# A change to a kernel

A Trainium2 kernel in raw Bass. Each change is traced through the code before it is run; then its result is given, and at the end why.

## The inputs

From the reference program:

~~~python
kernel_name = 'mk_gnn_resnorm_d2_gnn_r8_46cb7a'
~~~

The reference program's inputs, by name, type and shape:

~~~text
x: float32 [6250, 256]
src: int32 [106250]
dst: int32 [106250]
L0_gnn_hyperedge_attr: float32 [1250, 256]
L0_gnn_W: float32 [256, 256]
L0_gnn_att: float32 [1, 8, 64]
L1_gnn_W_gc: float32 [256, 256]
L1_gnn_b_gc: float32 [256]
L1_gnn_W_res: float32 [256, 256]
L1_gnn_b_res: float32 [256]
L1_gnn_Wg: float32 [256, 64]
L1_gnn_bg: float32 [64]
L1_gnn_w1: float32 [64, 256, 512]
L1_gnn_b1: float32 [64, 512]
L1_gnn_w2: float32 [64, 512, 256]
L1_gnn_b2: float32 [64, 256]
L1_gnn_gamma: float32 [256]
L1_gnn_beta: float32 [256]
~~~

## The kernel

This version passes the check below. Parts that the changes do not touch are left out, as marked.

~~~python
from contextlib import ExitStack
import concourse.bass as bass
from concourse import mybir
F32 = mybir.dt.float32
F16 = mybir.dt.float16
BF16 = mybir.dt.bfloat16
I32 = mybir.dt.int32
I16 = mybir.dt.int16
ALU = mybir.AluOpType
ACT = mybir.ActivationFunctionType
X = mybir.AxisListType.X
P = 128
NODES, FEAT = 6250, 256
NTILE = -(-NODES // P)
LAST = NODES - (NTILE - 1) * P
EDGES = 106250
# ... lines 17 to 21 left out
PAIR = 2 * P
NT = -(-2 * (EDGES // PAIR + NTILE) // 16) * 16
NTM = 4 * P
HEADS, CH = 8, 32
HYPER = 1250
# ... lines 27 to 32 left out
MT = (2 * NODES) // P + EXPERTS
ZCOLS = 7 * FEAT
assert MT % 7 == 0 and NT // 2 <= NTM
# ... lines 36 to 40 left out
assert 0 < EREST < P and P * NT < 2 * MIDDLE + 2048
# ... lines 42 to 67 left out
class EdgeScatter:
# ... lines 69 to 71 left out
    def on(self, pool):
        self.pool, self.bound = pool, pool.to_reg(P * NT - 1)
        return self
    def columns(self, first, last):
        for c in range(first, last):
# ... lines 77 to 79 left out
            self.pool.indirect_dma_start(self.table[:, :], bass.IndirectOffsetOnAxis(ap=self.slot[:, c:c + 1], axis=0),
                                         self.pay[:, c, :], None, bounds_check=self.bound,
# ... lines 82 to 90 left out
def phase_rank(nc, k):
    with ExitStack() as ctx:
        sb = lambda n, s, d: ctx.enter_context(nc.sbuf_tensor(n, s, d))
        ps = lambda n, s, d: ctx.enter_context(nc.psum_tensor(n, s, d))
        sem = k.sem
        key = sb("key", [P, 2, ECOL], I32)
        keyi = sb("keyi", [P, 2, ECOL], I32)
# ... lines 98 to 106 left out
        offi = sb("offi", [NTILE, ECOL], I32)
# ... lines 108 to 111 left out
        tilesi = sb("tilesi", [P, NTILE], I32)
# ... lines 113 to 118 left out
        tabi = sb("tabi", [P, 3, 4], I32)
        fill = sb("fill", [P, NT, 2], F32)
# ... lines 121 to 131 left out
        s_T = sem("column_totals_summed")
# ... lines 133 to 144 left out
        eqa = k.big1[:, :, :].rearrange("p i n -> p (i n)").bitcast(F16)[:, 0:EQA * ECOL].rearrange("p (b t) -> p b t", b=EQA)
        eq = [eqa[:, b, :] if b < EQA else eqb[:, b - EQA, :] for b in range(NTILE)]
        @block.sync
        def _(sp):
# ... lines 149 to 155 left out
            for j in range(3):
                sp.dma_start(k.tab[j, :].rearrange("(p t) -> p t", p=P), tabi[:, j, :]).then_inc(s_out, 16)
# ... lines 158 to 187 left out
        def _(act):
            act.wait_ge(s_const, 8)
            act.activation(upper16[:, :], k.upper[:, :], ACT.Copy).then_inc(s_u16, 1)
        @block.tensor
        def _(pe):
            pe.wait_ge(s_const, 8)
            pe.wait_ge(s_u16, 1)
            for j in range(2):
# ... lines 196 to 200 left out
                last.then_inc(s_T, 1)
# ... lines 202 to 217 left out
        def _(dve):
# ... lines 219 to 221 left out
            for j in range(2):
                o(dve.tensor_scalar(keyi[:, 1, :], key[:, j, :], 7, None, ALU.arith_shift_right))
                o(dve.tensor_copy(bucket[:, :], keyi[:, 1, :]))
                for b in range(NTILE):
                    dve.tensor_scalar(eq[b], bucket[:, :], float(b), None, ALU.is_equal).then_inc(s_eq, 1)
# ... lines 227 to 234 left out
                dve.wait_ge(s_T, j + 1)
# ... lines 236 to 269 left out
                o(dve.scalar_tensor_tensor(slot[:, :], keyi[:, 0, :], float(NT), keyi[:, 1, :], ALU.mult, ALU.add))
# ... lines 271 to 274 left out
                o(dve.tensor_tensor(cmp[:, :, :], ends[:, :].unsqueeze(1).to_broadcast([P, 4, NTILE]),
                                    tnum[:, :].unsqueeze(2).to_broadcast([P, 4, NTILE]), ALU.is_le))
# ... lines 277 to 282 left out
def phase_place(nc, k):
    with ExitStack() as ctx:
        sb = lambda n, s, d: ctx.enter_context(nc.sbuf_tensor(n, s, d))
# ... lines 286 to 295 left out
        oht = sb("onehot_tile", [P, RING, NT], F16)
# ... lines 297 to 300 left out
        HNT = NT // 2
# ... lines 302 to 307 left out
        s_mm = sem("projected")
        s_cp = sem("projection_copied")
        s_oh = sem("place_onehots_ready")
# ... lines 311 to 315 left out
        idle = k.idle
        block = ctx.enter_context(nc.Block())
        @block.sync
        def _(sp):
# ... lines 320 to 322 left out
            with sp.Fori(0, NTILE // 2) as i:
# ... lines 324 to 328 left out
            for c in range(HCH):
                t = NTILE + c
                rows = min(P, HYPER - c * P)
                sp.wait_ge(s_xfree, t + 1)
                sp.dma_start(xin[0:rows, t % 2, :], k.attr[c * P:c * P + rows, :]).then_inc(s_x[t % 2], 16)
                if rows < P:
                    sp.dma_start(xin[rows:rows + 1, t % 2, :], k.attr[HYPER - 1:HYPER, :]).then_inc(s_x[t % 2], 16)
# ... lines 336 to 344 left out
        def _(act):
            act.sem_inc(s_xfree, 2)
            act.sem_inc(s_cp, 2)
            def project(t, u, dst):
                act.wait_ge(s_tr, t + 1)
                act.activation(xT[:, u, :, :], pT[:, u, :, :], ACT.Copy).then_inc(s_xT, 1)
                act.wait_ge(s_mm, t + 1)
                act.sem_inc(idle["act"], 1)
                act.activation(dst, pX[:, u, 0:FEAT], ACT.Copy).then_inc(s_cp, 1)
            row = lambda t: k.big1[:, bass.ds(t, 1), :].rearrange("p a n -> p (a n)")
            with act.Fori(0, NTILE // 2) as i:
# ... lines 356 to 361 left out
            act.activation(bTs[:, 0:BANK], pC[0:HEADS, :], ACT.Copy, scale=-1.0).then_inc(s_bTs, 1)
            act.activation(bTs[:, BANK:2 * BANK], pX[0:HEADS, 0, :], ACT.Copy, scale=-1.0).then_inc(s_bTs, 1)
            act.activation(bTs[:, 2 * BANK:HCH * P], pX[0:HEADS, 1, 0:2 * P], ACT.Copy, scale=-1.0).then_inc(s_bTs, 1)
        @block.tensor
        def _(pe):
# ... lines 367 to 373 left out
            def place(n, r):
                pe.wait_ge(s_oh, n * 3 + 3)
# ... lines 376 to 381 left out
            def transpose(u, loaded):
                pe.wait_ge(s_x[u], loaded)
# ... lines 384 to 387 left out
            def project(t, u):
# ... lines 389 to 394 left out
                last.then_inc(s_mm, 1)
            with pe.Fori(0, NTILE // 2) as i:
# ... lines 397 to 416 left out
        def _(dve):
# ... lines 418 to 421 left out
            with dve.Fori(0, PLACED // RING) as i:
                for r in range(RING):
# ... lines 424 to 426 left out
                    at = lambda q: k.place[:, q, bass.ds(n, 1)]
                    e = k.pay1[:, bass.ds(n, 1), :].rearrange("p a b -> p (a b)")
                    for q in range(2):
                        dve.tensor_scalar(ohp[:, r, q, :], k.iota16[:, 0:P], at(0), e[:, q:q + 1], ALU.is_equal, ALU.mult).then_inc(s_oh, 1)
                    dve.tensor_scalar(oht[:, r, :], k.iota16[:, 0:NT], at(1), None, ALU.is_equal).then_inc(s_oh, 1)
            dve.wait_ge(s_w, 32)
            def logits(dst, rows, n, half):
                w = attb[:, :, half * CH:(half + 1) * CH].unsqueeze(1).to_broadcast([P, n, HEADS, CH])
                pv = prod[:, 0:n * FEAT].rearrange("p (i h c) -> p i h c", h=HEADS, c=CH)
                o(dve.tensor_tensor(pv, rows.rearrange("p i (h c) -> p i h c", c=CH), w, ALU.mult))
                o(dve.tensor_reduce(dst, pv, X, ALU.add))
            for r in range(NTILE // 7):
                dve.wait_ge(s_cp, 7 * r + 9)
                logits(k.a[:, 7 * r:7 * r + 7, :], k.big1[:, 7 * r:7 * r + 7, :], 7, 0)
# ... lines 441 to 447 left out
def phase_count(nc, k):
    with ExitStack() as ctx:
        sb = lambda n, s, d: ctx.enter_context(nc.sbuf_tensor(n, s, d))
        sem = k.sem
        Q, U = 4, 4
        edges = sb("edges", [P, NT, 2], F32)
        tab = sb("tabrow", [1, NTM], I32)
# ... lines 455 to 460 left out
        fill = sb("fillD", [P, NT, 2], F32)
        run = ctx.enter_context(nc.psum_tensor("running", [P, 3 * BANK], F32))
        s_in, loaded = k.inputs(32)
# ... lines 464 to 466 left out
        s_oh = sem("onehots_ready")
        s_mm = sem("counted")
# ... lines 469 to 477 left out
        idle = k.idle
        block = ctx.enter_context(nc.Block())
        @block.sync
        def _(sp):
            sp.dma_start(edges[:, :, :], k.SS.rearrange("(p t) c -> p t c", p=P)).then_inc(s_in, 16)
            sp.dma_start(tab[:, :], k.tab[0:1, :]).then_inc(s_in, 16)
            sp.wait_ge(s_z, 7)
            sp.dma_start(k.DS.rearrange("(p t) c -> p t c", p=P), fill[:, :, :]).then_inc(s_fill, 16)
            sp.wait_ge(s_in, loaded)
            sp.wait_ge(s_ed, 1)
            sp.dma_start(k.SS.rearrange("(p t) c -> p t c", p=P), edges[:, :, :]).then_inc(s_tot, 16)
            with sp.Fori(0, NT // Q) as i:
                for q in range(Q // 2):
                    bucket = sp.value_load(tab[0:1, bass.ds(i * (Q // 2) + q, 1)], min_val=0, max_val=NTILE)
# ... lines 492 to 514 left out
        def _(dve):
# ... lines 516 to 522 left out
            dve.wait_ge(s_in, loaded)
            dve.tensor_tensor(edges[:, :, :], edges[:, :, :], k.placed[:, :, :], ALU.add).then_inc(s_ed, 1)
            dve.wait_ge(s_ed, 1)
            with dve.Fori(0, NT // (U * Q)) as i:
                for u in range(U):
# ... lines 528 to 530 left out
                    for q in range(Q):
                        e = edges[:, bass.ds(n * Q + q, 1), :].rearrange("p a b -> p (a b)")
                        dve.tensor_scalar(ohn[:, u, q, :], k.iota16[:, 0:P], e[:, 0:1], None, ALU.is_equal).then_inc(s_oh, 1)
                        dve.tensor_scalar(ohe[:, u, q, :], k.iota16[:, :], e[:, 1:2], None, ALU.is_equal).then_inc(s_oh, 1)
        @block.tensor
        def _(pe):
# ... lines 537 to 539 left out
            last.then_inc(s_mm, 1)
            pe.wait_ge(s_mm, 1)
            pe.sem_inc(s_used, U)
            with pe.Fori(0, NT // (U * Q)) as i:
                for u in range(U):
                    n = i * U + u
                    for q in range(Q):
                        pe.wait_ge(s_oh, n * (2 * Q) + 2 * q + 2)
# ... lines 548 to 553 left out
                        last.then_inc(s_mm, 1)
                    pe.wait_ge(s_mm, n * Q + Q + 1)
                    pe.sem_inc(s_used, 1)
        @block.scalar
        def _(act):
            act.sem_inc(s_evac, 1)
            act.wait_ge(s_z, 7)
            act.wait_ge(s_in, loaded)
            def snapshot(b, u):
                ends = act.value_load(k.ends[0:1, bass.ds(b, 1)], min_val=1, max_val=NT)
                act.wait_ge(s_mm, ends + 1)
# ... lines 565 to 567 left out
                act.activation(snap[:, u, :], run[:, 0:HC], ACT.Copy, accum_out=k.degrun[:, bass.ds(b, 1)]).then_inc(s_snap, 1)
# ... lines 569 to 584 left out
            with act.Fori(1, NTILE // 2) as i:
# ... lines 586 to 600 left out
def phase_softmax(nc, k):
    with ExitStack() as ctx:
        sb = lambda n, s, d: ctx.enter_context(nc.sbuf_tensor(n, s, d))
# ... lines 604 to 636 left out
        idle = k.idle
# ... lines 638 to 640 left out
        def _(sp):
# ... lines 642 to 648 left out
            with sp.Fori(0, NTILE // 2 - 1) as i:
# ... lines 650 to 658 left out
        def _(dve):
# ... lines 660 to 678 left out
            def scale(i, u, g):
# ... lines 680 to 682 left out
                dve.tensor_tensor(xs[:, hs, :], row(k.big1, i)[:, g * HALF * CH:(g + 1) * HALF * CH].rearrange("p (h c) -> p h c", c=CH),
                                  rs[:, u, hs].unsqueeze(2).to_broadcast([P, HALF, CH]), ALU.mult).then_inc(s_xs, 1)
            def half(i, u, g, before, loaded):
# ... lines 686 to 693 left out
                if g == 0:
                    dve.wait_ge(s_lc[u], loaded)
# ... lines 696 to 705 left out
            def bucket(i, u, loaded):
                half(i, u, 0, True, loaded)
# ... lines 708 to 710 left out
            with dve.Fori(0, NTILE // 2) as i:
# ... lines 712 to 716 left out
            wide = dinv[:, :].unsqueeze(2).to_broadcast([P, NTILE, HEADS])
# ... lines 718 to 727 left out
        def _(act):
# ... lines 729 to 732 left out
            def split(i, u):
                act.activation(ai[:, u, :], row(a2, i), ACT.Copy).then_inc(s_ai, 1)
# ... lines 735 to 748 left out
            def keep(i, u):
                act.wait_ge(s_xs, i * 2 + 2)
                act.sem_inc(idle["act"], 1)
                act.activation(row(nt, i), ntop[:, u, :], ACT.Copy)
                act.activation(row(k.rD, i), rs[:, u, :], ACT.Copy).then_inc(s_kept, 1)
            def half(i, u, g, before, more):
                def ahead(j):
                    if g == 0:
                        lower(i, u, HALF + j, i * HEADS + j + 1)
                    elif more:
# ... lines 759 to 763 left out
                if g == 0 and more:
# ... lines 765 to 775 left out
            def bucket(i, u, before, more):
                half(i, u, 0, before, more)
                half(i, u, 1, before, more)
            split(0, 0)
            for h in range(HALF):
                lower(0, 0, h, None)
            bucket(0, 0, False, True)
            with act.Fori(0, NTILE // 2 - 1) as i:
                bucket(i * 2 + 1, 1, True, True)
                bucket(i * 2 + 2, 0, True, True)
            bucket(NTILE - 2, 1, True, True)
            bucket(NTILE - 1, 0, True, False)
            keep(NTILE - 1, 0)
        @block.tensor
        def _(pe):
            pe.wait_ge(s_z, 2)
            for g in range(2):
                for c, w in banks(0, HC):
                    last = pe.matmul(OE[:, g, c:c + w], Pb[:, 0, 0:P], Pb[:, 0, c:c + w], start=True, stop=True)
            last.then_inc(s_pm, 1)
            pe.wait_ge(s_pm, 1)
            pe.sem_inc(s_pm, 1)
            with pe.Fori(0, NTILE) as i:
                for g in range(2):
                    pe.wait_ge(s_xs, i * 2 + g + 1)
                    pe.sem_inc(idle["pe"], 1)
                    for c, w in banks(0, HYPER):
                        for j in range(HALF):
                            h = g * HALF + j
                            last = pe.matmul(OE[CH * j:CH * j + CH, g, c:c + w], xs[:, h, :], Pb[:, h, c:c + w],
                                             start=False, stop=True, skip_group_check=True)
                    last.then_inc(s_pm, 1)
def phase_messages_back(nc, k):
    with ExitStack() as ctx:
        sb = lambda n, s, d: ctx.enter_context(nc.sbuf_tensor(n, s, d))
        ps = lambda n, s, d: ctx.enter_context(nc.psum_tensor(n, s, d))
        sem = k.sem
        Q, B = 4, 4
        NI = NT // Q
        ROW = FEAT + HEADS
        Rl = sb("R_last", [P, HYPER], F32)
        binv = sb("binv", [P, HYPER], F32)
# ... lines 818 to 824 stand in the diff
        rest = sb("u_rest", [P, NTILE, 2 * HEADS], F32)
        uq = sb("uq", [P, 2, Q // 2, 3, 2 * HEADS], BF16)
        rows = sb("rowsS", [P, B, Q, ROW], F32)
        z = sb("zS", [P, Q, HEADS], F32)
        low = sb("lowS", [P, Q, HEADS], F32)
        w = sb("wS", [P, 2, Q, HEADS], F32)
        pO = ps("pO", [P, 2, Q, P], F32)
        pU = ps("pU", [P, 2, BANK], F32)
        pm = ps("pmS", [P, 2 * (Q // 2), BANK], F32)
        s_in, loaded = k.inputs(48)
        s_bc = sem("column_sums")
        s_sc = sem("oe_scaled")
        s_tp = sem("oe_transposed")
        s_oe = sem("oe_ready")
        s_tb = sem("hyperedge_rows_stored")
        s_z = sem("messages_zeroed")
        s_u3 = sem("u_parts_ready")
        s_idx = sem("source_idx_ready")
        s_oh = sem("source_oh_ready")
        s_g = [sem("hyperedge_rows_gathered%d" % b) for b in range(B)]
        s_T = sem("oh_transposed")
        s_Tc = sem("oh_transposes_copied")
        s_uq = sem("bucket_u_copied")
        s_U = sem("edge_u_summed")
        s_arg = sem("edge_exponents_ready")
        s_e = sem("edge_exps_ready")
        s_mul = sem("rows_weighted")
        s_mm = sem("messages_summed")
        s_add = sem("messages_kept")
        idle = k.idle
        block = ctx.enter_context(nc.Block())
        @block.sync
        def _(sp):
            sp.dma_start(Rl[:, :], k.total[:, 0:HYPER]).then_inc(s_in, 16)
            sp.dma_start(edges[:, :, :], k.SS.rearrange("(p t) c -> p t c", p=P)).then_inc(s_in, 16)
            sp.dma_start(tab[:, :], k.tab[2:3, :]).then_inc(s_in, 16)
            sp.wait_ge(s_oe, HCH // 2 + 1)
            sp.dma_start(k.OEB.rearrange("(c p) n -> p c n", p=P), oeb[:, :, :]).then_inc(s_tb, 16)
        @block.gpsimd
# ... lines 864 to 877 stand in the diff
            for c, n in banks(0, HYPER):
                last = pe.matmul(pm[:, c // BANK, 0:n], k.ones[:, :], Rl[:, c:c + n], start=True, stop=True)
            last.then_inc(s_bc, 1)
            pe.wait_ge(s_sc, 1)
            for r in range(HCH // 2):
                if r >= 2:
                    pe.wait_ge(s_oe, r)
                for c in range(2):
                    for g in range(2):
                        last = pe.transpose(pO[:, r % 2, 2 * c + g, :], k.oeT[:, g, (2 * r + c) * P:(2 * r + c + 1) * P],
                                            k.ident[:, :])
                last.then_inc(s_tp, 1)
            pe.wait_ge(s_oe, HCH // 2 + 1)
            def transpose(n, u):
                pe.wait_ge(s_oh, n + 1)
                pe.wait_ge(s_Tc, n + 1)
                pe.sem_inc(idle["pe"], 1)
                for q in range(Q):
                    last = pe.transpose(pO[:, u % 2, q, :], oh[:, u % B, q, :], k.ident[:, :])
                last.then_inc(s_T, 1)
            def edge_u(n, u):
                pe.wait_ge(s_Tc, n + 3)
                pe.wait_ge(s_uq, n * (Q // 2) + Q // 2)
                pe.wait_ge(s_arg, n + 1)
                pe.sem_inc(idle["pe"], 1)
                for q in range(Q):
                    for part in range(3):
                        last = pe.matmul(pU[:, u % 2, q * 2 * HEADS:(q + 1) * 2 * HEADS], ohT[:, u % 2, q, :],
                                         uq[:, u % 2, q // 2, part, :], start=(part == 0), stop=(part == 2))
                last.then_inc(s_U, 1)
            def sums(n, u):
                pe.wait_ge(s_mul, n + 1)
                pe.sem_inc(idle["pe"], 1)
                for q in range(Q):
                    g = q // 2
                    if q % 2 == 0:
                        pe.wait_ge(s_add, n * (Q // 2) + g + 1)
                        pe.sem_inc(idle["pe"], 1)
                    last = pe.matmul(pm[:, (u % 2) * (Q // 2) + g, 0:FEAT], oh[:, u % B, q, :], rows[:, u % B, q, 0:FEAT],
                                     start=(q % 2 == 0), stop=(q % 2 == 1))
                    if q % 2:
                        last.then_inc(s_mm, 1)
            transpose(0, 0)
            transpose(1, 1)
            edge_u(0, 0)
            def step(n, u, left):
                if left > 1:
                    edge_u(n + 1, u + 1)
                if left > 2:
                    transpose(n + 2, u + 2)
                sums(n, u)
            with pe.Fori(0, NI // B - 1) as i:
                for u in range(B):
                    step(i * B + u, u, B)
            for u in range(B):
                step(NI - B + u, u, B - u)
        @block.scalar
        def _(act):
            act.wait_ge(s_in, loaded)
            for r in range(HCH // 2):
                act.wait_ge(s_tp, r + 1)
                act.activation(oeb[:, 2 * r:2 * r + 2, 0:FEAT], pO[:, r % 2, :, :].rearrange("p (c g) n -> p c (g n)", c=2),
# ... lines 940 to 963 stand in the diff
                    copy(n + 2, u + 2)
            with act.Fori(0, NI // B - 1) as i:
                for u in range(B):
                    step(i * B + u, u, B)
            for u in range(B):
                step(NI - B + u, u, B - u)
        @block.vector
        def _(dve):
            o = k.order.on(dve)
            dve.sem_inc(s_U, 2)
            dve.sem_inc(s_arg, 2)
            dve.sem_inc(s_add, Q)
            o(dve.tensor_copy(u3[:, :, 0, :], k.u[:, :, :]))
            o(dve.tensor_tensor(rest[:, :, :], k.u[:, :, :], u3[:, :, 0, :], ALU.subtract))
            o(dve.tensor_copy(u3[:, :, 1, :], rest[:, :, :]))
            o(dve.tensor_tensor(rest[:, :, :], rest[:, :, :], u3[:, :, 1, :], ALU.subtract))
            o(dve.tensor_copy(u3[:, :, 2, :], rest[:, :, :]))
            dve.sem_inc(s_u3, 1)
            dve.memset(k.big1[:, :, :], 0.0).then_inc(s_z, 1)
            dve.wait_ge(s_bc, 1)
            for c, n in banks(0, HYPER):
                o(dve.tensor_scalar(binv[:, c:c + n], pm[:, c // BANK, 0:n], 1.0, None, ALU.max))
            o(dve.reciprocal(binv[:, :], binv[:, :]))
            o(dve.tensor_tensor(k.oeT[:, :, 0:HYPER], k.oeT[:, :, 0:HYPER],
                                binv[:, :].unsqueeze(1).to_broadcast([P, 2, HYPER]), ALU.mult))
            o(dve.tensor_copy(k.oeT[:, :, HYPER:HC], k.oeT[:, :, HYPER - 1:HYPER]))
            o(dve.memset(k.oeT[:, :, HC:], 0.0))
            dve.sem_inc(s_sc, 1)
# ... lines 992 to 1001 stand in the diff
                dve.wait_ge(s_U, n + 3)
                dve.wait_ge(s_g[u % B], gathered)
                dve.sem_inc(idle["dve"], 1)
                o(dve.scalar_tensor_tensor(low[:, :, :], b, 0.2, uu[:, :, HEADS:], ALU.mult, ALU.add))
                o(dve.tensor_tensor(z[:, :, :], b, uu[:, :, 0:HEADS], ALU.add))
                o(dve.tensor_tensor(z[:, :, :], z[:, :, :], low[:, :, :], ALU.max))
                dve.tensor_scalar(z[:, :, :], z[:, :, :], 0.0, None, ALU.min).then_inc(s_arg, 1)
            def weigh(n, u):
# ... lines 1010 to 1043 stand in the diff
                                k.rD[:, :, :].unsqueeze(3).to_broadcast([P, NTILE, HEADS, CH]), ALU.mult))
def phase_first_norm(nc, k):
    with ExitStack() as ctx:
        sb = lambda n, s, d: ctx.enter_context(nc.sbuf_tensor(n, s, d))
        sem = k.sem
        K = 7
        xc = sb("xc", [P, 2, K, FEAT], F32)
        sq = sb("sq", [P, 2, K, FEAT], F32)
        mean = sb("mean", [P, NTILE], F32)
        var = sb("var", [P, NTILE], F32)
        dsq = sb("dsq", [P, NTILE], F32)
        s_x = [sem("xc_loaded0"), sem("xc_loaded1")]
        s_z = sem("xc_zeroed")
        s_used = sem("xc_used")
        s_v = sem("variance_ready")
        s_sd = sem("deviation_ready")
        s_h = sem("h_ready")
        s_st = [sem("h_stored0"), sem("h_stored1")]
        block = ctx.enter_context(nc.Block())
        @block.sync
        def _(sp):
            for r in range(NTILE // K):
                u = r % 2
                if r < 2:
                    sp.wait_ge(s_z, 1)
                else:
                    sp.wait_ge(s_used, r - 1)
                full = K if r < NTILE // K - 1 else K - 1
                sp.dma_start(xc[:, u, 0:full, :], k.x[r * K * P:(r * K + full) * P, :].rearrange("(i p) n -> p i n", p=P)).then_inc(s_x[u], 16)
                if full < K:
                    sp.dma_start(xc[0:LAST, u, full, :], k.x[(NTILE - 1) * P:NODES, :]).then_inc(s_x[u], 16)
            for r in range(NTILE // K):
                sp.wait_ge(s_h, r + 1)
                sp.dma_start(k.H[r * K * P:(r + 1) * K * P, :].rearrange("(i p) n -> p i n", p=P), sq[:, r % 2, :, :]).then_inc(s_st[r % 2], 16)
            sp.wait_ge(s_st[0], 64)
            sp.wait_ge(s_st[1], 48)
        @block.scalar
        def _(act):
            act.wait_ge(s_v, 1)
# ... lines 1083 to 1085 left out
        def _(dve):
# ... lines 1087 to 1089 left out
            bc = lambda t, r: t[:, r * K:(r + 1) * K].unsqueeze(2).to_broadcast([P, K, FEAT])
            for r in range(NTILE // K):
                y = k.big1[:, r * K:(r + 1) * K, :]
# ... lines 1093 to 1106 left out
            for r in range(NTILE // K):
                y = k.big1[:, r * K:(r + 1) * K, :]
# ... lines 1109 to 1112 left out
def phase_gather(nc, k):
    with ExitStack() as ctx:
        sb = lambda n, s, d: ctx.enter_context(nc.sbuf_tensor(n, s, d))
        ps = lambda n, s, d: ctx.enter_context(nc.psum_tensor(n, s, d))
        sem = k.sem
        Q, B = 4, 4
        edges = sb("edgesT", [P, NT, 2], F32)
        tab = sb("tabrowT", [1, NTM], I32)
        idx = sb("idx", [P, NT], I32)
        oh = sb("ohT", [P, B, Q, P], F32)
        rows = sb("rows", [P, B, Q, FEAT + 1], F32)
# ... lines 1124 to 1127 left out
        s_in, loaded = k.inputs(32)
        s_m0 = sem("m_zeroed")
        s_idx = sem("idx_ready")
        s_oh = sem("oh_ready")
        s_g = [sem("rows_gathered%d" % b) for b in range(B)]
        s_mm = sem("rows_summed")
        s_add = sem("m_added")
        idle = k.idle
        block = ctx.enter_context(nc.Block())
        NI = NT // Q
        @block.sync
        def _(sp):
            sp.dma_start(edges[:, :, :], k.DS.rearrange("(p t) c -> p t c", p=P)).then_inc(s_in, 16)
            sp.dma_start(tab[:, :], k.tab[1:2, :]).then_inc(s_in, 16)
# ... lines 1142 to 1147 left out
        def _(pool):
            bound = pool.to_reg(NTILE * P - 1)
            pool.wait_ge(s_idx, 1)
            for n in range(NI):
                if n >= B:
                    pool.wait_ge(s_mm, (n - B) * (Q // 2) + Q // 2)
                for q in range(Q):
                    pool.indirect_dma_start(rows[:, n % B, q, 0:FEAT], None, k.H[:, :],
                                            bass.IndirectOffsetOnAxis(ap=idx[:, n * Q + q:n * Q + q + 1], axis=0),
                                            bounds_check=bound).then_inc(s_g[n % B], 16)
        @block.tensor
        def _(pe):
            with pe.Fori(0, NI // B) as i:
                for u in range(B):
                    n = i * B + u
                    pe.wait_ge(s_oh, n + 1)
                    pe.wait_ge(s_g[u], i * (16 * Q) + 16 * Q)
                    pe.sem_inc(idle["pe"], 1)
                    for q in range(Q):
# ... lines 1167 to 1170 left out
                        last = pe.matmul(pm[:, (u % 2) * (Q // 2) + g, 0:FEAT + 1], oh[:, u, q, :], rows[:, u, q, :],
                                         start=(q % 2 == 0), stop=(q % 2 == 1))
                        if q % 2:
                            last.then_inc(s_mm, 1)
        @block.vector
        def _(dve):
            dve.sem_inc(s_add, Q)
            dve.memset(rows[:, :, :, FEAT:], 1.0).then_inc(s_m0, 1)
            dve.memset(zero[:, :], 0.0).then_inc(s_z, 1)
            dve.wait_ge(s_in, loaded)
            dve.tensor_copy(idx[:, :], edges[:, :, 1]).then_inc(s_idx, 1)
            dve.memset(k.big2[:, :, :], 0.0).then_inc(s_m0, 1)
            dve.wait_ge(s_m0, 2)
            def prepare(n, u):
                dve.tensor_tensor(oh[:, u, :, :], k.iota[:, :].unsqueeze(1).to_broadcast([P, Q, P]),
                                  edges[:, bass.ds(n * Q, Q), 0:1].to_broadcast([P, Q, P]), ALU.is_equal).then_inc(s_oh, 1)
            def add(n, u, more):
                to = [dve.value_load(tab[0:1, bass.ds(n * (Q // 2) + g, 1)], min_val=0, max_val=NTILE - 1) for g in range(Q // 2)]
                dve.wait_ge(s_mm, n * (Q // 2) + Q // 2)
                dve.sem_inc(idle["dve"], 1)
                if more:
                    prepare(n + B, u)
                for g in range(Q // 2):
                    m = k.big2[:, bass.ds(to[g], 1), :].rearrange("p a n -> p (a n)")
                    dve.wait_ge(s_add, n * (Q // 2) + g + Q)
                    dve.tensor_tensor(m, m, pm[:, (u % 2) * (Q // 2) + g, 0:FEAT + 1], ALU.add).then_inc(s_add, 1)
            for u in range(B):
                prepare(u, u)
            with dve.Fori(0, NI // B - 1) as i:
                for u in range(B):
                    add(i * B + u, u, True)
            for u in range(B):
                add(NI - B + u, u, False)
def phase_route(nc, k):
    with ExitStack() as ctx:
        sb = lambda n, s, d: ctx.enter_context(nc.sbuf_tensor(n, s, d))
# ... lines 1207 to 1228 left out
        e3i = sb("e3i", [P, E], I32)
# ... lines 1230 to 1232 left out
        t2i = sb("t2i", [P, 2], I32)
# ... lines 1234 to 1238 left out
        s_w, loaded = k.inputs(96)
# ... lines 1240 to 1245 left out
        s_mm = sem("x3_summed")
# ... lines 1247 to 1259 left out
        idle = k.idle
        block = ctx.enter_context(nc.Block())
        def tiles(eng, body):
            with eng.Fori(0, NTILE // 2) as i:
# ... lines 1264 to 1266 left out
        def skewed(eng, step):
            step(-2, 0, 1, 0, 0)
            step(-1, 1, 1, 1, 0)
            with eng.Fori(0, NTILE // 2 - 1) as i:
                for u in range(2):
                    step(i * 2 + u, u, 1, 1, 1)
            step(NTILE - 3, 0, 1, 1, 1)
            step(NTILE - 2, 1, 0, 1, 1)
            step(NTILE - 1, 0, 0, 0, 1)
# ... lines 1276 to 1287 left out
        def _(pool):
# ... lines 1289 to 1292 left out
            def body(t, u):
                pool.wait_ge(s_tr, t + 1)
                pool.sem_inc(idle["pool"], 1)
                pool.tensor_copy(st[:, u, 2:4, :].rearrange("p c n -> p (c n)"),
                                 k.big1[:, bass.ds(t, 1), :].rearrange("p a n -> p (a n)")).then_inc(s_x, 1)
            tiles(pool, body)
        @block.tensor
        def _(pe):
            pe.wait_ge(s_w, loaded)
            pe.sem_inc(s_tr, 2)
            pe.sem_inc(s_mm, 2)
# ... lines 1304 to 1318 left out
            def multiply(t, u):
# ... lines 1320 to 1324 left out
                last.then_inc(s_mm, 1)
# ... lines 1326 to 1332 left out
            def step(t, u, one, two, three):
                if one:
                    transpose(t + 2, u)
                if three:
                    transpose3(t, u)
                if two:
                    multiply(t + 1, 1 - u)
                if three:
                    logits(t, u)
            skewed(pe, step)
# ... lines 1343 to 1350 left out
        def _(act):
# ... lines 1352 to 1356 left out
            def copy(t, u):
                act.wait_ge(s_mm, t + 1)
                act.wait_ge(s_tr, t + 3)
                act.sem_inc(idle["act"], 1)
                act.activation(sT[:, u, :, :], pT[:, u, :, :], ACT.Copy).then_inc(s_sT, 1)
            def copy3(t, u):
                act.wait_ge(s_tr3, t + 1)
                act.sem_inc(idle["act"], 1)
                act.activation(x3T[:, u, :, :].rearrange("p c n -> p (c n)"), p3[:, u, 0:2 * P], ACT.Copy).then_inc(s_x3T, 1)
            def keep(t, u):
                act.wait_ge(s_x3, t + 3)
                act.sem_inc(idle["act"], 1)
                act.activation(k.big2[:, bass.ds(t, 1), 0:FEAT].rearrange("p a n -> p (a n)"), x3[:, u, :],
                               ACT.Copy).then_inc(s_keep, 1)
            def step(t, u, one, two, three):
                if one:
                    copy(t + 2, u)
                if three:
                    copy3(t, u)
                if two:
                    keep(t + 1, 1 - u)
            skewed(act, step)
# ... lines 1379 to 1381 left out
        def _(dve):
# ... lines 1383 to 1389 left out
            dve.wait_ge(s_w, loaded)
# ... lines 1391 to 1397 left out
            def add(t, u):
                dve.wait_ge(s_mm, t + 3)
                dve.wait_ge(s_keep, t + 1)
                dve.sem_inc(idle["dve"], 1)
                dve.tensor_tensor(x3[:, u, :], pX[:, u, 0:FEAT], bias[:, 0, :], ALU.add).then_inc(s_x3, 1)
# ... lines 1403 to 1407 left out
            def step(t, u, one, two, three):
                if one and (isinstance(t, int) is False or t < NTILE - 3):
                    stage(t + 3, 1 - u)
                if two:
                    add(t + 1, 1 - u)
                if three:
                    logits(t, u)
            stage(0, 0)
            skewed(dve, step)
            dve.wait_ge(s_L, NTILE + 2)
            dve.wait_ge(s_cst, 2)
            wide = lambda t: t.unsqueeze(2).to_broadcast([P, NTILE, E])
            num = k.iota[:, 0:E].unsqueeze(1).to_broadcast([P, NTILE, E])
            for j in range(2):
# ... lines 1422 to 1425 left out
                o(dve.tensor_tensor(A[j][:, :, :], num, wide(first[:, :]), ALU.is_equal))
# ... lines 1427 to 1450 left out
            o(dve.tensor_tensor(cmp2[:, :, :], e3[:, 1, :].unsqueeze(1).to_broadcast([P, 2, E]),
                                tn2[:, :].unsqueeze(2).to_broadcast([P, 2, E]), ALU.is_le))
# ... lines 1453 to 1461 left out
            o(dve.tensor_tensor(rank[:, :, :], rank[:, :, :], e3[:, 2, :].unsqueeze(1).to_broadcast([P, NTILE, E]), ALU.add))
# ... lines 1463 to 1470 left out
def phase_dispatch(nc, k):
    with ExitStack() as ctx:
        sb = lambda n, s, d: ctx.enter_context(nc.sbuf_tensor(n, s, d))
        sem = k.sem
        idx = sb("didx", [P, 2, 2], I32)
        rows = sb("drows", [P, 2, FEAT], F32)
        s_st = sem("rows_staged")
        s_sc = [sem("rows_scattered0"), sem("rows_scattered1")]
        idle = k.idle
        block = ctx.enter_context(nc.Block())
        @block.scalar
        def _(act):
            def stage(t, u, used):
# ... lines 1484 to 1486 left out
                act.activation(idx[:, u, :], k.sidx[:, bass.ds(t, 1), :].rearrange("p a n -> p (a n)"), ACT.Copy).then_inc(s_st, 1)
                act.activation(rows[:, u, :], k.big2[:, bass.ds(t, 1), 0:FEAT].rearrange("p a n -> p (a n)"), ACT.Copy).then_inc(s_st, 1)
            for u in range(2):
                stage(u, u, None)
            with act.Fori(1, NTILE // 2) as i:
# ... lines 1492 to 1495 left out
        def _(pool):
            bound = pool.to_reg(MT * P - 1)
            def scatter(t, u):
                pool.wait_ge(s_st, t * 2 + 2)
                pool.sem_inc(idle["pool"], 1)
                for j in range(2):
                    pool.indirect_dma_start(k.xbuf[:, :], bass.IndirectOffsetOnAxis(ap=idx[:, u, j:j + 1], axis=0),
                                            rows[:, u, :], None, bounds_check=bound, oob_is_err=False).then_inc(s_sc[u], 16)
            with pool.Fori(0, NTILE // 2) as i:
# ... lines 1505 to 1509 left out
def phase_experts(nc, k):
    with ExitStack() as ctx:
        sb = lambda n, s, d: ctx.enter_context(nc.sbuf_tensor(n, s, d))
# ... lines 1513 to 1515 left out
        B = 4
        tab = sb("etab", [1, 2 * P], I32)
# ... lines 1518 to 1529 left out
        s_in, loaded = k.inputs(32)
# ... lines 1531 to 1536 left out
        s_g = sem("gelu_ready")
# ... lines 1538 to 1541 left out
        idle = k.idle
        block = ctx.enter_context(nc.Block())
        def tiles(eng, body):
            with eng.Fori(0, MT // B) as i:
# ... lines 1546 to 1549 left out
        def _(sp):
            sp.dma_start(tab[:, :], k.etab[:, :]).then_inc(s_in, 16)
            sp.dma_start(b1r[:, :], k.b1[:, :]).then_inc(s_in, 16)
            sp.wait_ge(s_in, loaded)
            def load(t, u, i):
                e = sp.value_load(tab[0:1, bass.ds(t, 1)], min_val=0, max_val=EXPERTS - 1)
# ... lines 1556 to 1563 left out
        def _(pe):
            pe.wait_ge(s_in, loaded)
# ... lines 1566 to 1572 left out
            def hidden(t, w, loaded):
                u = w % 2
                pe.wait_ge(s_ld[w], loaded)
# ... lines 1576 to 1581 left out
                pe.wait_ge(s_g, t + 1)
# ... lines 1583 to 1588 left out
            def outputs(t, w):
# ... lines 1590 to 1593 left out
                pe.wait_ge(s_g, t + 3)
# ... lines 1595 to 1599 left out
            with pe.Fori(0, MT // B) as i:
# ... lines 1601 to 1605 left out
        def _(act):
            act.wait_ge(s_in, loaded)
            act.sem_inc(s_g, 2)
            act.wait_ge(s_b, 1)
            def body(t, u, i):
                e = act.value_load(tab[0:1, bass.ds(t, 1)], min_val=0, max_val=EXPERTS - 1)
# ... lines 1612 to 1616 left out
                last.then_inc(s_g, 1)
            tiles(act, body)
        @block.vector
        def _(dve):
# ... lines 1621 to 1624 left out
            def rows(t, u):
# ... lines 1626 to 1632 left out
            rows(0, 0)
            with dve.Fori(0, MT // B) as i:
                for u in range(B):
                    rows(i * B + u + 1, u + 1)
# ... lines 1637 to 1639 left out
        def _(pool):
# ... lines 1641 to 1647 left out
            with pool.Fori(0, MT // 2) as i:
# ... lines 1649 to 1651 left out
def phase_combine(nc, k):
    with ExitStack() as ctx:
        sb = lambda n, s, d: ctx.enter_context(nc.sbuf_tensor(n, s, d))
        sem = k.sem
        idx = sb("cidx", [P, 2, 2], I32)
        rows = sb("crows", [P, 2, 2, FEAT], F32)
        s_idx = sem("cidx_ready")
        s_g = [sem("y_gathered0"), sem("y_gathered1")]
        s_add = sem("y_added")
        idle = k.idle
        block = ctx.enter_context(nc.Block())
        @block.gpsimd
        def _(pool):
            bound = pool.to_reg(MT * P - 1)
            def gather(t, u):
                pool.wait_ge(s_idx, t + 1)
                pool.sem_inc(idle["pool"], 1)
                for j in range(2):
                    pool.indirect_dma_start(rows[:, u, j, :], None, k.ybuf[:, :],
                                            bass.IndirectOffsetOnAxis(ap=idx[:, u, j:j + 1], axis=0),
                                            bounds_check=bound).then_inc(s_g[u], 16)
            with pool.Fori(0, NTILE // 2) as i:
# ... lines 1674 to 1677 left out
        def _(dve):
            def prepare(t, u):
                dve.tensor_copy(idx[:, u, :], k.gidx[:, bass.ds(t, 1), :].rearrange("p a n -> p (a n)")).then_inc(s_idx, 1)
            def add(t, u, i):
                y = k.big2[:, bass.ds(t, 1), 0:FEAT].rearrange("p a n -> p (a n)")
                dve.wait_ge(s_g[u], i * 32 + 32)
                dve.sem_inc(idle["dve"], 1)
                for j in range(2):
                    dve.scalar_tensor_tensor(y, rows[:, u, j, :], k.gate[:, j, bass.ds(t, 1)], y, ALU.mult, ALU.add).then_inc(s_add, 1)
                    dve.wait_ge(s_add, t * 2 + j + 1)
                    dve.sem_inc(idle["dve"], 1)
            for u in range(2):
                prepare(u, u)
            with dve.Fori(0, NTILE // 2 - 1) as i:
                for u in range(2):
                    add(i * 2 + u, u, i)
                    prepare(i * 2 + u + 2, u)
            add(NTILE - 3, 0, NTILE // 2 - 1)
            prepare(NTILE - 1, 0)
            add(NTILE - 2, 1, NTILE // 2 - 1)
            add(NTILE - 1, 0, NTILE // 2)
def phase_last_norm(nc, k):
    with ExitStack() as ctx:
        sb = lambda n, s, d: ctx.enter_context(nc.sbuf_tensor(n, s, d))
# ... lines 1702 to 1716 left out
        s_in, loaded = k.inputs(32)
# ... lines 1718 to 1730 left out
        idle = k.idle
        block = ctx.enter_context(nc.Block())
        @block.sync
        def _(sp):
            sp.dma_start(gb[:, 0, :], k.gamma.partition_broadcast(P)).then_inc(s_in, 16)
            sp.dma_start(gb[:, 1, :], k.beta.partition_broadcast(P)).then_inc(s_in, 16)
            for r in range(NR):
                sp.wait_ge(s_o, r + 1)
                full = K if r < NR - 1 else K - 1
                sp.dma_start(k.out[r * K * P:(r * K + full) * P, :].rearrange("(i p) n -> p i n", p=P),
                             k.big1[:, r * K:r * K + full, :]).then_inc(s_out, 16)
            sp.dma_start(k.out[(NTILE - 1) * P:NODES, :], k.big1[0:LAST, NTILE - 1, :]).then_inc(s_out, 16)
            sp.wait_ge(s_out, stored)
        @block.gpsimd
        def _(pool):
            pool.affine_select(out=mask[:, :], in_=k.ones[:, 0:1], compare_op=ALU.is_ge, fill=0.0,
                               base=LAST - 1, pattern=[[0, 1]], channel_multiplier=-1).then_inc(s_mask, 1)
            pool.wait_ge(s_in, loaded)
            pool.tensor_tensor(k.big1[:, :, :], k.big1[:, :, :], gb[:, 1, :].unsqueeze(1).to_broadcast([P, NTILE, FEAT]),
# ... lines 1750 to 1756 left out
        def _(act):
# ... lines 1758 to 1765 left out
            with act.Fori(0, NR) as r:
# ... lines 1767 to 1769 left out
                for c in range(K):
                    t = bass.ds(r * K + c, 1)
                    last = act.activation(sq[:, 0, c, :], k.big1[:, t, :].rearrange("p a n -> p (a n)"), ACT.Square,
# ... lines 1773 to 1777 left out
        def _(dve):
# ... lines 1779 to 1781 left out
            dve.wait_ge(s_in, loaded)
# ... lines 1783 to 1787 left out
            o(dve.tensor_tensor(y, y, mean[:, :].unsqueeze(1).to_broadcast([P, NTILE, FEAT]), ALU.subtract))
# ... lines 1789 to 1803 left out
            o(dve.tensor_tensor(y, y, scale[:, :].unsqueeze(1).to_broadcast([P, NTILE, FEAT]), ALU.mult))
            dve.wait_ge(s_xb, 1)
            tile = lambda m, r, c: m[:, bass.ds(r * K + c, 1), 0:FEAT].rearrange("p a n -> p (a n)")
            with dve.Fori(0, NR) as r:
                o.enter(r, 2)
                for c in range(K):
                    last = dve.scalar_tensor_tensor(tile(k.big1, r, c), tile(k.big2, r, c), 1.0, tile(k.big1, r, c), ALU.mult, ALU.add,
# ... lines 1811 to 1821 left out
            with dve.Fori(0, NR) as r:
                for c in range(K):
                    t = bass.ds(r * K + c, 1)
                    last = dve.tensor_scalar(tile(k.big1, r, c), tile(k.big1, r, c), mu[:, t], var[:, t], ALU.add, ALU.mult)
# ... lines 1826 to 1828 left out
def gnn_resnorm_kernel(nc, x, src, dst, attr, W, att, W_gc, b_gc, W_res, b_res, Wg, bg, w1, b1, w2, b2, gamma, beta, out):
    with ExitStack() as ctx:
# ... lines 1831 to 1839 left out
        k.idle = {e: k.sem("idle_" + e) for e in ("pool", "act", "pe", "sp", "dve")}
# ... lines 1841 to 1844 left out
        sb = lambda n, s, d: ctx.enter_context(nc.sbuf_tensor(n, s, d))
        k.SS = k.dram("slots_by_source", (P * NT, 2), F32)
        k.DS = k.dram("slots_by_target", (P * NT, 2), F32)
        k.tab = k.dram("tile_tables", (3, NTM), I32)
        k.LC = k.dram("negative_log_counts", (NTILE, P, HC), F32)
        k.total = k.dram("total_counts", (P, HC), F32)
        k.OEB = k.dram("hyperedge_rows", (HCH * P, FEAT + HEADS), F32)
# ... lines 1852 to 1854 left out
        k.etab = k.dram("expert_of_tile", (1, 2 * P), I32)
# ... lines 1856 to 1862 left out
        k.ends = sb("ends_int", [P, NTILE], I32)
# ... lines 1864 to 1866 left out
        k.big1 = sb("big1", [P, NTILE, FEAT], F32)
        lasting, k.sem = k.sem, early_sem
        sort = ExitStack()
        with sort:
            k.oeT = sort.enter_context(nc.sbuf_tensor("oeT", [P, 2, HCH * P], F32))
            with ExitStack() as edges:
                eb = lambda n, s, d: edges.enter_context(nc.sbuf_tensor(n, s, d))
                k.iota16 = eb("iota16", [P, HC], F16)
                k.degrun = eb("running_degree", [P, NTILE], F32)
                k.slotD = eb("target_slot", [P, ECOL], I32)
                k.pay = eb("pay", [P, 2, ECOL, 2], F32)
                k.targets = EdgeScatter(k.DS, k.slotD, k.pay[:, 1, :, :], [k.sem("target_edges_scattered0"), k.sem("target_edges_scattered1")])
                with ExitStack() as sources:
                    ub = lambda n, s, d: sources.enter_context(nc.sbuf_tensor(n, s, d))
                    k.slotS = ub("source_slot", [P, ECOL], I32)
                    k.pay1 = ub("pay_plus_one", [P, PLACED, 2], F32)
                    k.place = ub("place", [P, 2, PLACED], F32)
                    k.placed = ub("placed", [P, NT, 2], F32)
# ... lines 1885 to 1918 left out
~~~

## The check

Each version is built for the chip and then run in the instruction-level simulator with its race detector on. The run must end, and the outputs must be finite and agree with the reference within bounds. A version can fail by a data race, a semaphore race, a deadlock, NaN or inf, wrong values, a read of memory that it has not written, or a refusal by the build. The simulator fills memory that was never written with NaN and refuses most reads of bytes that still belong to an earlier tile.

## Change 1, to the kernel above

~~~diff
--- before.py
+++ after.py
@@ -818,7 +818,7 @@
         oeb = sb("oeb", [P, HCH, ROW], F32)
         edges = sb("edgesS", [P, NT, 2], F32)
         tab = sb("tabrowS", [1, NTM], I32)
-        idx = sb("idxS", [P, B, Q], I32)
+        idx = sb("idxS", [P, NT], I32)
         oh = sb("ohS", [P, B, Q, P], F32)
         ohT = sb("ohTS", [P, 2, Q, P], BF16)
         u3 = sb("u3", [P, NTILE, 3, 2 * HEADS], BF16)
@@ -864,14 +864,14 @@
         def _(pool):
             bound = pool.to_reg(HCH * P - 1)
             pool.wait_ge(s_tb, 16)
-            with pool.Fori(0, NI // B) as i:
-                for u in range(B):
-                    pool.wait_ge(s_idx, i * B + u + 1)
-                    pool.sem_inc(idle["pool"], 1)
-                    for q in range(Q):
-                        pool.indirect_dma_start(rows[:, u, q, :], None, k.OEB[:, :],
-                                                bass.IndirectOffsetOnAxis(ap=idx[:, u, q:q + 1], axis=0),
-                                                bounds_check=bound).then_inc(s_g[u], 16)
+            pool.wait_ge(s_idx, 1)
+            for n in range(NI):
+                if n >= B:
+                    pool.wait_ge(s_mm, (n - B) * (Q // 2) + Q // 2)
+                for q in range(Q):
+                    pool.indirect_dma_start(rows[:, n % B, q, :], None, k.OEB[:, :],
+                                            bass.IndirectOffsetOnAxis(ap=idx[:, n * Q + q:n * Q + q + 1], axis=0),
+                                            bounds_check=bound).then_inc(s_g[n % B], 16)
         @block.tensor
         def _(pe):
             pe.wait_ge(s_in, loaded)
@@ -940,24 +940,30 @@
                                ACT.Copy).then_inc(s_oe, 1)
             act.activation(oeb[:, :, FEAT:], k.bE[:, :, :], ACT.Copy).then_inc(s_oe, 1)
             act.sem_inc(s_Tc, 2)
-            def copy(n, u):
-                act.wait_ge(s_T, n + 1)
+            def buckets(n, u):
+                at = [act.value_load(tab[0:1, bass.ds(n * (Q // 2) + q, 1)], min_val=0, max_val=NTILE - 1) for q in range(Q // 2)]
                 act.wait_ge(s_U, n + 1)
                 act.sem_inc(idle["act"], 1)
+                for q in range(Q // 2):
+                    act.activation(uq[:, u % 2, q, :, :].rearrange("p s n -> p (s n)"),
+                                   u3[:, bass.ds(at[q], 1), :, :].rearrange("p a s n -> p (a s n)"), ACT.Copy).then_inc(s_uq, 1)
+            def copy(n, u):
+                act.wait_ge(s_U, n + 1)
+                act.wait_ge(s_T, n + 1)
+                act.sem_inc(idle["act"], 1)
                 act.activation(ohT[:, u % 2, :, :], pO[:, u % 2, :, :], ACT.Copy).then_inc(s_Tc, 1)
-                for q in range(Q // 2):
-                    b = act.value_load(tab[0:1, bass.ds(n * (Q // 2) + q, 1)], min_val=0, max_val=NTILE - 1)
-                    act.activation(uq[:, u % 2, q, :, :].rearrange("p s n -> p (s n)"),
-                                   u3[:, bass.ds(b, 1), :, :].rearrange("p a s n -> p (a s n)"), ACT.Copy).then_inc(s_uq, 1)
             def exp(n, u):
                 act.wait_ge(s_arg, n + 3)
                 act.sem_inc(idle["act"], 1)
                 act.activation(w[:, u % 2, :, :], z[:, :, :], ACT.Exp).then_inc(s_e, 1)
             act.wait_ge(s_u3, 1)
-            copy(0, 0)
-            copy(1, 1)
+            for u in range(2):
+                buckets(u, u)
+                copy(u, u)
             exp(0, 0)
             def step(n, u, left):
+                if left > 2:
+                    buckets(n + 2, u + 2)
                 if left > 1:
                     exp(n + 1, u + 1)
                 if left > 2:
@@ -992,10 +998,8 @@
             dve.wait_ge(s_in, loaded)
             dve.wait_ge(s_z, 1)
             def prepare(n, u):
-                cols = bass.ds(n * Q, Q)
-                dve.tensor_scalar(idx[:, u % B, :], edges[:, cols, 1], 0.0, None, ALU.max).then_inc(s_idx, 1)
                 dve.tensor_tensor(oh[:, u % B, :, :], k.iota[:, :].unsqueeze(1).to_broadcast([P, Q, P]),
-                                  edges[:, cols, 0:1].to_broadcast([P, Q, P]), ALU.is_equal).then_inc(s_oh, 1)
+                                  edges[:, bass.ds(n * Q, Q), 0:1].to_broadcast([P, Q, P]), ALU.is_equal).then_inc(s_oh, 1)
             def exponents(n, u, gathered):
                 uu = pU[:, u % 2, 0:Q * 2 * HEADS].rearrange("p (q h) -> p q h", q=Q)
                 b = rows[:, u % B, :, FEAT:]
@@ -1010,34 +1014,45 @@
                 r = rows[:, u % B, :, 0:FEAT].rearrange("p q (h c) -> p q h c", c=CH)
                 dve.wait_ge(s_e, n + 1)
                 dve.tensor_tensor(r, r, w[:, u % 2, :, :].unsqueeze(3).to_broadcast([P, Q, HEADS, CH]), ALU.mult).then_inc(s_mul, 1)
-            def add(n, u):
+            def buckets(n):
+                return [dve.value_load(tab[0:1, bass.ds(n * (Q // 2) + g, 1)], min_val=0, max_val=NTILE - 1) for g in range(Q // 2)]
+            def add(n, u, at):
                 for g in range(Q // 2):
-                    b = dve.value_load(tab[0:1, bass.ds(n * (Q // 2) + g, 1)], min_val=0, max_val=NTILE - 1)
-                    m = k.big1[:, bass.ds(b, 1), :].rearrange("p a n -> p (a n)")
-                    dve.wait_ge(s_mm, n * (Q // 2) + g + 1)
+                    m = k.big1[:, bass.ds(at[g], 1), :].rearrange("p a n -> p (a n)")
                     dve.wait_ge(s_add, n * (Q // 2) + g + Q)
-                    dve.sem_inc(idle["dve"], 1)
                     dve.tensor_tensor(m, m, pm[:, (u % 2) * (Q // 2) + g, 0:FEAT], ALU.add).then_inc(s_add, 1)
             for u in range(B):
                 prepare(u, u)
             exponents(0, 0, 16 * Q)
             weigh(0, 0)
-            def step(n, u, left, gathered):
-                if left > 1:
+            exponents(1, 1, 16 * Q)
+            weigh(1, 1)
+            def step(n, u, gathered, more):
+                at = buckets(n - 1)
+                dve.wait_ge(s_mm, n * (Q // 2))
+                dve.sem_inc(idle["dve"], 1)
+                prepare(n + B - 1, u + B - 1)
+                if more:
                     exponents(n + 1, u + 1, gathered)
+                add(n - 1, u - 1, at)
+                if more:
                     weigh(n + 1, u + 1)
-                if left == B:
-                    dve.wait_ge(s_mm, n * (Q // 2) + Q // 2)
-                    dve.sem_inc(idle["dve"], 1)
-                    prepare(n + B, u)
-                add(n, u)
+            def last(n, u, gathered):
+                at = buckets(n - 1)
+                dve.wait_ge(s_mm, n * (Q // 2))
+                dve.sem_inc(idle["dve"], 1)
+                if n + 1 < NI:
+                    exponents(n + 1, u + 1, gathered)
+                add(n - 1, u - 1, at)
+                if n + 1 < NI:
+                    weigh(n + 1, u + 1)
             with dve.Fori(0, NI // B - 1) as i:
                 o.enter(i, 3 * B)
-                for u in range(B):
-                    step(i * B + u, u, B, i * (16 * Q) + (32 if u == B - 1 else 16) * Q)
+                for u in range(1, B + 1):
+                    step(i * B + u, u, i * (16 * Q) + (32 if u + 1 >= B else 16) * Q, True)
                 o.leave(NI // B - 1)
-            for u in range(B):
-                step(NI - B + u, u, min(B - u, B - 1), 16 * Q * (NI // B))
+            for u in range(1, B + 1):
+                last(NI - B + u, u, 16 * Q * (NI // B))
             dve.wait_ge(s_add, NI * (Q // 2) + Q)
             o(dve.tensor_tensor(k.big1[:, :, :].rearrange("p i (h c) -> p i h c", c=CH),
                                 k.big1[:, :, :].rearrange("p i (h c) -> p i h c", c=CH),
~~~

### Trace

1. The diff, hunk by hunk.
- 818: `idx` goes from `[P, B, Q]` to `[P, NT]`, I32.
- 864: the gpsimd block loses its `Fori`. It waits once on `s_idx` for 1, then unrolls NI rounds, with waits on `s_mm` from n = 4. It reads `idx[:, n*Q+q]` and writes `rows[:, n % B, q]`, incrementing `s_g[n % B]`.
- 940: on the scalar engine, `copy` splits into `buckets` (two `value_load`s, writes `uq`, increments `s_uq`) and `copy` (writes `ohT`, increments `s_Tc`). `buckets(n + 2)` moves ahead of `exp(n + 1)`.
- 992: `prepare` on the vector engine loses the `tensor_scalar` into `idx` and its `then_inc(s_idx, 1)`. The write of `oh` stays.
- 1010: `add` runs one round late, registers are loaded by `buckets(n - 1)`, the prologue gains `exponents(1, 1)` and `weigh(1, 1)`, the loop runs u = 1..4, and the tail is `last`.

2. Constants. `EDGES // PAIR` = 106250 // 256 = 415 and NTILE = 49, so 2*464 = 928, already a multiple of 16: NT = 928 and NI = 232. With I32, `idx` grows from 64 bytes to 3712 bytes per partition. The total cannot be formed from the printed tensors, and the growth is 3.6 KiB.

3. Scalar engine, first trips. `buckets(0, 0)` reads `tab` after `act.wait_ge(s_in, loaded)` and waits for `s_U` at 1; the vector engine gives 2 through `dve.sem_inc(s_U, 2)`. It writes `uq[:, 0]` from `u3` after `act.wait_ge(s_u3, 1)`, and `s_uq` reaches 2. `copy(0, 0)` waits for `s_T` at 1, the transposes of round 0. `buckets(1, 1)` needs `s_U` at 2, which is met. Round 2 rewrites `uq[:, 0]`: can `edge_u(0)` still be reading it? `act.wait_ge(s_U, 3)` demands the increment attached to the last matmul of `edge_u(0)`. The same count protects `ohT[:, 0]` in `copy(2, 2)`. Closed.

4. Does moving `buckets(n + 2)` before `exp(n + 1)` form a cycle? At n = 0 it needs `s_U` at 3, from `edge_u(0)`. That needs `s_Tc` at 3, `s_uq` at 2 and `s_arg` at 1: start value 2 plus `copy(0)`, `buckets(0)`, and start value 2. None waits on `exp(1)`. No cycle here.

5. Vector engine order, assuming the gathers arrive. `exponents(1, 1)` overwrites the single `z` only after `weigh(0, 0)` waited for `s_e` at 1, so `exp(0)` has read it. It waits for `s_U` at 4, from `edge_u(1)` in the tensor engine's step 0, issued before `sums(0)`. Gather counts: step i = 0, u = 1 reads slot 2 and wants 64; u = 3 reads round 4, slot 0, and wants 128; u = 4 reads round 5, slot 1, and wants 128. Each slot gets 4*16 = 64 per visit, so these agree.

6. `oh` reuse: step n waits `s_mm` for 2n, meaning rounds 0..n-1 summed, and then `prepare(n + 3)` writes slot (n - 1) % 4. For n = 1 that is slot 0 after `s_mm` = 2. Middle, n = 100: `s_mm` = 200, round 103, slot 3, last used by round 99. The last loop step is n = 228, preparing round 231, the final one. `last` runs n = 229..232, and n = 232 only adds round 231. `o.enter(i, 3 * B)` matches three `o(...)` calls in each of four steps. These counts agree.

7. `pm` reuse: `sums(n)` waits `s_add` for 2n+g+1 against a start of 4. Round 2, g = 0 needs 5, so `add(0)` group 0 is complete. `add(0)` sits in step 1 and needs only `s_mm` 2. Nothing circular.

8. Gather side: `rows[:, n % B]` is rewritten after `s_mm` reaches (n-4)*2+2, the sums of round n-4. At n = 4 that is 2; at n = 231 it is 456. The offset operand is now `idx[:, n*Q+q : n*Q+q+1]`, a `[P, 1]` column, and its last column is 927 < 928. In shape it is legal.

9. Who writes `idx`? The old writer was `dve.tensor_scalar(idx[:, u % B, :], edges[:, cols, 1], 0.0, None, ALU.max).then_inc(s_idx, 1)`, and it is deleted. Going through each engine of this phase:
- sync stores and loads `Rl`, `edges`, `tab` and `oeb`;
- scalar writes `oeb`, `ohT`, `uq` and `w`;
- tensor writes only PSUM;
- vector writes `u3`, `rest`, `big1`, `binv`, `oeT`, `oh`, `low`, `z` and `rows`.
No line names `idx` as a destination.

10. Could a writer sit in an unseen line? The phase has no gaps: no lines of it are marked as left out, and old lines 818-824, 864-877, 940-963, 992-1001 and 1010-1043 are exactly the old-side ranges of the five hunks. The fourth hunk begins at `dve.wait_ge(s_in, loaded)` and `dve.wait_ge(s_z, 1)` and adds nothing between them and `prepare`. Its offset, 992 to 998, equals the six lines gained by the third hunk, so no insertion hides before it. The phase is fully visible.

11. Who raises `s_idx`? It is created as `s_idx = sem("source_idx_ready")`. Its only increment was attached to the deleted instruction. Could it hold 1 at entry? The old pool loop waited for i*B+u+1, starting at 1 for the first `prepare`, which is counting from 0. No `sem_inc(s_idx, ...)` stands anywhere in the phase. So `pool.wait_ge(s_idx, 1)` is never met.

12. Consequence. The pool queue stops before its first gather and `s_g[0]` stays 0. The vector engine finishes four `prepare`s, then stops in `exponents(0, 0, 64)` at `dve.wait_ge(s_g[0], 64)`. The scalar engine stops in `exp(0, 0)` at `s_arg` 3, since `s_arg` holds 2. The tensor engine completes transposes 0 and 1 and `edge_u(0)`, then either goes on to `edge_u(1)` (`s_Tc` 4, `s_uq` 4, `s_arg` 2, all met) and `transpose(2)` (`s_oh` 3, `s_Tc` 3, met), and stops in `sums(0)` at `s_mul` 1. All wait for ever.

13. Does anything fail earlier? The never-written `idx` would be read as offsets, but only behind the unmet wait, so that read is not reached. The accesses before the stop are those of steps 3 and 4, and they are ordered.

14. Weighing: the missing index conversion leaves a wait with no increment, certain on every schedule and met before the uninitialised read it also causes. The rest of the reordering holds in its counts. The forecast is a hang in the messages phase.

Verdict before the run: it deadlocks (chance of passing: 2 in 100).

### Result

The version deadlocked.

~~~text
DeadlockException: Deadlock detected!
simulate(): machine quiescent with 5 timeline(s) still parked — deadlock:
  The program has branches, so an instruction said to be still to come may never run.
  Core 0: PL is stuck at I-5852 (DMACopy, kernel.py:872): source_idx_ready (Sem180) is 0 and must be >= 1. Nothing found on this core adds to it.
  Core 0: ACT is stuck at I-7447 (EventSemaphore, just before kernel.py:958): edge_exponents_ready (Sem190) is 2 and must be >= 3. DVE I-7815 (TensorScalarPtr, kernel.py:1012) would add 1, but comes 4 instructions after I-7808, where DVE is stuck; 7 more instructions would add to it.
  Core 0: DVE is stuck at I-7808 (EventSemaphore, just before kernel.py:1009): hyperedge_rows_gathered0 (Sem182) is 0 and must be >= 64. PL I-5852 (DMACopy, kernel.py:872) would add 16, but PL is stuck at it; 231 more instructions would add to it.
  Core 0: PE is stuck at I-7112 (EventSemaphore, just before kernel.py:916): rows_weighted (Sem192) is 0 and must be >= 1. DVE I-7817 (TensorTensor, kernel.py:1016) would add 1, but comes 5 instructions after I-7808, where DVE is stuck; 7 more instructions would add to it.
  Core 0: SP is stuck at I-8364 (EventSemaphore, just after kernel.py:862): barrier_Pool_Activation_PE_DVE_SP_release (Sem97) is 0 and must be >= 1. PL I-8367 (EventSemaphore, just before kernel.py:1907) would add 4, but comes 931 instructions after I-5852, where PL is stuck; 8 more instructions would add to it.
~~~

## Trying a fix

Steps 9 and 11 found it: `source_idx_ready` (Sem180) is 0, nothing adds to it, and PL stops at I-5852. A repair must fill all 928 columns of `idx`, keep the clamp at 0.0 and raise `s_idx` once, after `edges` has loaded.

~~~diff
--- before.py
+++ after.py
@@ -998,4 +998,5 @@
             dve.wait_ge(s_in, loaded)
             dve.wait_ge(s_z, 1)
+            dve.tensor_scalar(idx[:, :], edges[:, :, 1], 0.0, None, ALU.max).then_inc(s_idx, 1)
             def prepare(n, u):
                 dve.tensor_tensor(oh[:, u % B, :, :], k.iota[:, :].unsqueeze(1).to_broadcast([P, Q, P]),
~~~

One conversion after the wait on `s_in` writes every offset that the gathers read, and its increment meets `pool.wait_ge(s_idx, 1)`. No later line rewrites `idx`, and the full-size tensor was already built, so the patch adds no space. The risk is a fault in the reordered rounds that the hang hid. The printed counts for `s_g`, `s_mm`, `s_U`, `s_arg` and `s_add` agree through round 231, so a pass is likely. Chance of passing: 90 in 100.

The patched version passed the check.

The run confirms that one conversion with its increment lets the gathers start, and that the later rounds end with values within bounds; the patched version was not run on a chip. The patch cures the fault and gives up nothing of the change: the one wait on `s_idx` and the unrolled gathers remain. The conversion could also stand before `dve.wait_ge(s_bc, 1)`, provided that `dve.wait_ge(s_in, loaded)` moves ahead of it.

## Why change 1 failed

A wait needs an increment that can reach it; the rule comes from the code and the message. Before the change, each `prepare` filled a slot of `idx` and raised `s_idx`, and the pool block counted those rounds before it gathered. The Trainium skill's page on debugging hangs names unsatisfiable semaphore waits as a cause of kernel hangs, so a chip would hang too (not run).

The trace in hindsight. The forecast was right, and steps 9 to 11 decided it. Two side remarks say too much, without touching the forecast. Step 7 says that `add(0)` needs only `s_mm` 2, but `exponents(2, 2, ...)` stands before it in the same queue, so `s_U` 5 and `s_g[2]` 64 must come first. Step 13 says that the accesses before the stop are those of steps 3 and 4, but the four `prepare`s, the scaling of `oeT` and the store of `oeb` also run before it. Step 9 sets out to go through each engine but leaves out the pool block, whose gathers write `rows` and only read `idx`; its finding stands. The result confirms where step 12 says that PL, DVE, ACT and PE stop, and the counts that they wait for; that step did not follow SP, which the message shows parked at the barrier. The unwritten `idx` of step 13 was not reached, and the patched version fills the whole tensor before `s_idx` rises. The counts of steps 3 to 8 for later rounds were not exercised by the failing run; the patched version keeps those lines and passed.

To carry over. When a change removes or moves an instruction that raises a semaphore, check that every wait left on that semaphore can still get the increments it needs, and that whatever the instruction wrote still has a writer before it is read. A conversion hoisted out of a loop, as here, needs its single write and its increment added, and not only the old ones removed.
